# A change to a kernel

A Trainium2 kernel in raw Bass. Each change is traced through the code before it is run; then its result is given, and at the end why.

## The inputs

From the reference program:

~~~python
kernel_name = 'mk_perceiver_d1_seqx_r8_eab2a7'
~~~

The reference program's inputs, by name, type and shape:

~~~text
x: float32 [1, 128, 512]
ctx_4096: float32 [1, 2048, 512]
L0_attn_w_qkv: float32 [6144, 512]
L0_attn_w_dense: float32 [512, 4096]
L0_ffn_W_gate: float16 [1792, 512]
L0_ffn_W_up: float16 [1792, 512]
L0_ffn_W_down: float16 [512, 1792]
~~~

## The kernel

This version passes the check below. Parts that the changes do not touch are left out, as marked.

~~~python
from contextlib import ExitStack
import concourse.bass as bass
from concourse import mybir
ALU = mybir.AluOpType
ACT = mybir.ActivationFunctionType
AX_X = mybir.AxisListType.X
F32 = mybir.dt.float32
F32R = mybir.dt.float32r
F16 = mybir.dt.float16
BF16 = mybir.dt.bfloat16
U32 = mybir.dt.uint32
P = 128
TB = 4
RAW_SLOTS = 6
EARLY_SLOTS = 1
AHEAD = 4
WT_SLOTS = 12
TP_BANKS = 3
TURN_SLOTS = 4
TURN_LEAD, HIGH_LEAD, LOW_LEAD = 5, 4, 4
LOW_SHARE = 3
REFILL = 12
GATE_FROM, UP_FROM, DOWN_UNTIL = 1, 33, 3
GATE_EVERY, UP_EVERY, DOWN_EVERY = 3, 4, 2
ATT_SLOTS = 4
PROBS_BY, VALUES_BY = 3, 1
LEAD = 3
EPS = 1e-5
MASKED = -1e30
def plan_blocks(n_ctx, n_kv, n_q):
    blocks = [("ctx", i) for i in range(n_ctx)]
    others = [(kind, i) for i in range(n_kv) for kind in "kv"]
    assert len(others) == AHEAD
    for g in range(AHEAD):
        blocks += [others[g], ("q", g)]
    for g in range(AHEAD, n_q):
        blocks += [("dense", g - AHEAD), ("q", g)]
    return blocks + [("dense", g) for g in range(n_q - AHEAD, n_q)]
def perceiver_layer_kernel(nc: bass.Bass, x, ctx_in, w_qkv, w_dense, w_gate, w_up, w_down, out):
    _, S, D = x.shape
    SK = ctx_in.shape[1]
    HD = w_dense.shape[1]
    M = w_gate.shape[0]
    DH = 128
    KVD = (w_qkv.shape[0] - HD) // 2
    KVH = KVD // DH
    G = HD // KVD
    BW = TB * P
    assert S == P and D == BW and G == TB and SK % BW == 0 and M % (4 * 64) == 0
    SCALE = float(DH) ** -0.5
    NCTX, NKV, NQ = SK // BW, KVD // BW, HD // BW
    BLOCKS = plan_blocks(NCTX, NKV, NQ)
    NB = len(BLOCKS)
    EARLY_BLOCKS = RAW_SLOTS + EARLY_SLOTS
    NU = NB * TB
# ... lines 56 to 62 left out
    PC_IN = D // 4 // 64
    PC_DN = M // 4 // 64
    JG, JD = M // 32, D // 32
    NF = -(-PC_DN // 2)
    with ExitStack() as ctx:
        def sb(name, shape, dt=F32):
            return ctx.enter_context(nc.sbuf_tensor(name, shape, dt))
        def sem(name):
            return ctx.enter_context(nc.semaphore(name))
        raw = sb("raw", [P, RAW_SLOTS, TB, BW])
# ... lines 73 to 76 left out
        x_sb = sb("x_sb", [P, D])
        x1_sb = sb("x1_sb", [P, D])
        xn_sb = sb("xn_sb", [P, D])
        xT_hi = sb("xT_hi", [P, TB, P], F32R)
        xT_lo = sb("xT_lo", [P, TB, P], F32R)
        kT = sb("kT", [P, KVH, P])
        v_hi = sb("v_hi", [P, KVH, P], F32R)
        v_lo = sb("v_lo", [P, KVH, P], F32R)
        qk_sb = sb("qk_sb", [P, BW])
        qT = sb("qT", [P, G * P])
        p_sb = sb("p_sb", [P, G, P])
        pT_hi = sb("pT_hi", [P, G * P], F32R)
        pT_lo = sb("pT_lo", [P, G * P], F32R)
        aT_hi = sb("aT_hi", [P, ATT_SLOTS, G, P], F32R)
        aT_lo = sb("aT_lo", [P, ATT_SLOTS, G, P], F32R)
        ident = sb("ident", [P, P])
        ident_b = sb("ident_b", [P, P], BF16)
        mask = sb("mask", [P, G, P], BF16)
        stats = sb("stats", [P, 3, 2, 6])
        mv = sb("mv", [P, 3, 2])
        rstd = sb("rstd", [P, 3])
        var_eps = sb("var_eps", [P, 3])
        minus_half = sb("minus_half", [P, 1])
        x_max = sb("x_max", [P, NCTX])
        x_negmax = sb("x_negmax", [P, 2])
        x_sum = sb("x_sum", [P, NCTX])
        x_tot = sb("x_tot", [P, 2])
        s_max = sb("s_max", [P, NQ, G])
        s_negmax = sb("s_negmax", [P, NQ, G])
        s_sum = sb("s_sum", [P, NQ, G])
        s_inv = sb("s_inv", [P, NQ, G])
        flat = ffn_wt[:].rearrange("p a b -> p (a b)")
        xp_sb = flat[:, 0:SK].rearrange("p (b n) -> p b n", b=NCTX)
        xpT_sb = flat[:, SK:2 * SK].rearrange("p (b n) -> p b n", b=NCTX)
        early = flat[:, 2 * SK:2 * SK + EARLY_SLOTS * TB * BW].rearrange("p (s t n) -> p s t n", s=EARLY_SLOTS, t=TB)
        def raw_slot(b):
            if b < EARLY_BLOCKS:
                return b, (raw[:, b] if b < RAW_SLOTS else early[:, b - RAW_SLOTS]), None
            if b == NB - 1:
                return raw_slot(NB - 5)[0], raw[:, raw_slot(NB - 5)[0]], NB - 5
            s = (b - EARLY_BLOCKS) % RAW_SLOTS
            return s, raw[:, s], (b - EARLY_BLOCKS if b < EARLY_BLOCKS + RAW_SLOTS else b - RAW_SLOTS)
        def raw_count(b):
            before = raw_slot(b)[2]
            parts = 4 if by_dve[TB * b] else 0 if b == 0 else 1
            return 16 * parts + (0 if before is None else raw_count(before))
        GROW = M * 2
        area = raw[:].rearrange("p s t n -> p (s t n)")
        down_blocks = (NB - 7, NB - 6)
        down_at = raw_slot(down_blocks[0])[0] * TB * BW
        down_raw = area[:, down_at:down_at + GROW]
        x2_sb, out_sb = area[:, 0:D], area[:, D:2 * D]
        x3T_hi, x3T_lo = (area[:, n * D:n * D + D // 2].bitcast(F16).rearrange("p (c t) -> p c t", c=TB)
                          for n in (2, 3))
        silu_sb = [area[:, (4 + f) * D:(5 + f) * D] for f in range(NF)]
        h_sb = [area[:, (8 + f) * D:(9 + f) * D] for f in range(NF)]
        assert 12 * D <= down_at and raw_slot(down_blocks[1])[0] == raw_slot(down_blocks[0])[0] + 1
        assert 2 * PC_DN + 2 * NF <= 2 * WT_SLOTS and 2 * NF <= WT_SLOTS
        down_w = [wt_hi[:, k] if k < WT_SLOTS else wt_lo[:, 2 * NF + k - WT_SLOTS] for k in range(2 * PC_DN)]
        hT_hi, hT_lo = wt_lo[:, 0:NF], wt_lo[:, NF:2 * NF]
        bank = [ctx.enter_context(nc.psum_tensor(f"bank{i}", [P, BW], F32)) for i in range(8)]
        tp = bank[0:TP_BANKS]
        x_scores = bank[3:3 + NCTX]
        norm_bank = [[bank[7], bank[6]], [bank[5], bank[6]], [bank[5], bank[6]]]
        x_half = [bank[7][:, 0:D // 2], bank[3][:, 0:D // 2]]
        scores, xpose, att_out, dense = bank[4:8]
        dense_last = bank[3]
        def proj_bank(n):
            return dense if n % 2 == 0 and n < 2 * NKV + AHEAD else bank[3]
        raw_landed = [sem(f"raw_landed{i}") for i in range(EARLY_BLOCKS)]
        ctx0_landed = [sem(f"ctx0_landed{c}") for c in range(TB)]
        x_landed = sem("x_landed")
        ffn_landed = [sem(f"ffn_landed{i}") for i in range(3)]
        out_stored = sem("out_stored")
        consts_ready = sem("consts_ready")
        unit_transposed = sem("unit_transposed")
        unit_turned = sem("unit_turned")
        hi_ready = sem("hi_ready")
        turned_hi_ready = sem("turned_hi_ready")
        shared_lo_ready = sem("shared_lo_ready")
        lo_ready = sem("lo_ready")
        turned_lo_ready = sem("turned_lo_ready")
        unit_used = sem("unit_used")
        dense_half = sem("dense_half")
        var_ready = sem("var_ready")
        rstd_ready = sem("rstd_ready")
        norm_ready = sem("norm_ready")
        normT_ready = sem("normT_ready")
        xpose_ready = sem("xpose_ready")
        normT_hi_ready = sem("normT_hi_ready")
        normT_lo_ready = sem("normT_lo_ready")
        qkT_ready = sem("qkT_ready")
        x_negmax_ready = sem("x_negmax_ready")
        x_exp_ready = sem("x_exp_ready")
        x_pT_ready = sem("x_pT_ready")
        x_pT_copied = sem("x_pT_copied")
        x_pv_done = sem("x_pv_done")
        qk_copied = sem("qk_copied")
        v_hi_ready = sem("v_hi_ready")
        v_lo_ready = sem("v_lo_ready")
        scored = sem("scored")
        negmax_ready = sem("negmax_ready")
        exp_ready = sem("exp_ready")
        inv_ready = sem("inv_ready")
        probs_ready = sem("probs_ready")
        pT_ready = sem("pT_ready")
        pT_hi_ready = sem("pT_hi_ready")
        pT_lo_ready = sem("pT_lo_ready")
        att_ready = sem("att_ready")
        aT_hi_ready = sem("aT_hi_ready")
        aT_lo_ready = sem("aT_lo_ready")
        dve_done = sem("dve_done")
        ffn_wt_ready = [sem(f"ffn_wt_ready{i}") for i in range(3)]
        gate_ready = sem("gate_ready")
        up_ready = sem("up_ready")
        silu_ready = sem("silu_ready")
        h_ready = sem("h_ready")
        hT_ready = sem("hT_ready")
# ... lines 195 to 199 left out
        def block_src(kind, i):
            if kind == "dense":
                return w_dense[:, i * BW:(i + 1) * BW].rearrange("(t p) n -> p t n", p=P)
            return ctx_in[0][i * BW:(i + 1) * BW].rearrange("(t p) n -> p t n", p=P)
        def wait_lo(eng, u):
            signal = shared_lo_ready if shared[u] else turned_lo_ready if by_dve[u] else lo_ready
            eng.wait_ge(signal, nth_low[u] + 1)
        def quadrant_src(kind, i, q):
            rows = {"q": w_qkv[0:HD], "k": w_qkv[HD:HD + KVD], "v": w_qkv[HD + KVD:]}[kind]
            return rows[i * BW:(i + 1) * BW, q * P:(q + 1) * P].rearrange("(j b) d -> b j d", b=32)
        def wait_block_used(eng, b):
            if by_dve[TB * b]:
                eng.wait_ge(unit_turned, nth[TB * b + TB - 1] + 1)
            else:
                eng.wait_ge(unit_transposed, nth[TB * b + TB - 1] + 1)
# ... lines 215 to 221 left out
        PROJ = [k for k in BLOCKS if k[0] in "kvq"]
        QK = [k for k in PROJ if k[0] != "v"]
        COPY, XPOSE, SCORE, EXP, INVERSE, PROBS, VALUES = range(7)
# ... lines 225 to 240 left out
        X_AHEAD = NCTX * TB + TURN_SLOTS
        PV_AHEAD = NCTX * TB + WT_SLOTS
        STEPS = range(NCTX * TB, NU)
        AFTER_NORM = [0, NCTX]
        def ahead(step, lead):
            return max(step + lead + 1, PV_AHEAD + lead - HIGH_LEAD + (step - STEPS[0]) * REFILL // 16)
        def due(step, stage):
            return [k for k in PROJ if when.get((k, stage)) == step]
# ... lines 249 to 261 left out
            def load_ffn(w, i):
                pc = ffn_pc[w]
                dst = ffn_raw[w].bitcast(F16).rearrange("p (j d) -> p j d", j=ffn_j[w])
                src = ffn_dram[w][:, i * pc * 64:(i + 1) * pc * 64].rearrange("(j b) d -> b j d", b=32)
                sp.dma_start(dst[32 * i:32 * i + 32], src).then_inc(ffn_landed[w], 16)
# ... lines 267 to 300 left out
        CONSTS = 7
        @block.gpsimd
        def _(pool):
            def inverse_root(k):
                pool.wait_ge(var_ready, k + 1)
                nc.gpsimd.tensor_tensor(rstd[:, k:k + 1], var_eps[:, k:k + 1], minus_half[:],
                                        ALU.pow).then_inc(rstd_ready, 1)
# ... lines 308 to 318 left out
            def lows_to(n):
                for u in range(done[0], min(n, NU)):
                    if by_dve[u] and not shared[u]:
                        pool.wait_ge(turned_hi_ready, nth[u] + 1)
                        nc.gpsimd.tensor_tensor(wt_lo[:, u % WT_SLOTS, :], turned[:, nth[u] % TURN_SLOTS, :],
                                                wt_hi[:, u % WT_SLOTS, :].bitcast(F32),
                                                ALU.subtract).then_inc(turned_lo_ready, 1)
                done[0] = max(done[0], min(n, NU))
# ... lines 327 to 339 left out
        def _(pe):
            done = [0]
            def transposes_to(n):
                for u in range(done[0], min(n, NU)):
                    if by_dve[u]:
                        continue
                    b, c = divmod(u, TB)
                    slot, src, _ = raw_slot(b)
                    tp_bank = tp[nth[u] % TP_BANKS]
                    if b == 0:
                        pe.wait_ge(ctx0_landed[c], 16)
                    elif c == 0:
                        pe.wait_ge(raw_landed[slot], raw_count(b))
                    if nth[u] >= TP_BANKS:
                        wait_lo(pe, tp_units[nth[u] - TP_BANKS])
                    for t in range(TB):
                        last = nc.tensor.transpose(tp_bank[:, t * P:(t + 1) * P],
                                                   src[:, t, c * P:(c + 1) * P], ident[:])
                    last.then_inc(unit_transposed, 1)
                done[0] = max(done[0], min(n, NU))
            def transpose4(dst, tile_of, signal):
                for t in range(TB):
                    last = nc.tensor.transpose(dst[:, t * P:(t + 1) * P], tile_of(t), ident[:])
                last.then_inc(signal, 1)
            def transpose_norm(k):
                for n in range(2):
                    pe.wait_ge(norm_ready, 2 * k + n + 1)
                    for t in range(2):
                        last = nc.tensor.transpose(norm_bank[k][n][:, t * P:(t + 1) * P],
                                                   xn_sb[:, (2 * n + t) * P:(2 * n + t + 1) * P], ident[:])
                    last.then_inc(normT_ready, 1)
            def left(n):
                kind, i = PROJ[n]
                if kind == "v":
                    pe.wait_ge(v_lo_ready, i + 1)
                else:
                    pe.wait_ge(qk_copied, QK.index(PROJ[n]) + 1)
            def product(u):
                b, c = divmod(u, TB)
                kind, i = BLOCKS[b]
                first, final = c == 0, c == TB - 1
                if kind == "dense":
                    hi, lo, dst = aT_hi[:, i % ATT_SLOTS, c, :], aT_lo[:, i % ATT_SLOTS, c, :], dense
                    first, final = first and i == 0, final and i == NQ - 1
                    if c == 0:
                        pe.wait_ge(aT_lo_ready, i + 1)
                    if first:
                        left(2 * NKV + AHEAD - 2)
                elif kind == "ctx":
                    hi, lo, dst = xT_hi[:, c, :], xT_lo[:, c, :], x_scores[i]
                else:
                    n = PROJ.index((kind, i))
                    hi, lo, dst = xT_hi[:, c, :], xT_lo[:, c, :], proj_bank(n)
                    if c == 0 and n >= 2:
                        left(n - 1 if proj_bank(n) is proj_bank(n - 1) else n - 2)
                wait_lo(pe, u)
                w_hi, w_lo = wt_hi[:, u % WT_SLOTS, :], wt_lo[:, u % WT_SLOTS, :]
                if b in AFTER_NORM:
                    k = AFTER_NORM.index(b)
                    pe.wait_ge(normT_hi_ready, 2 * k + c // 2 + 1)
                    nc.tensor.matmul(dst[:], hi, w_hi, start=first, stop=False)
                    nc.tensor.matmul(dst[:], hi, w_lo, start=False, stop=False)
                    if c == TB - 1:
                        for t in range(TB):
                            pe.wait_ge(normT_lo_ready, 2 * k + t // 2 + 1)
                            w_hi = wt_hi[:, (u - c + t) % WT_SLOTS, :]
                            nc.tensor.matmul(dst[:], xT_lo[:, t, :], w_hi, start=False,
                                             stop=(t == TB - 1)).then_inc(unit_used, 1)
                elif b == NB - 1:
                    s = slice(0, BW // 2)
                    nc.tensor.matmul(dst[:, s], hi, w_hi[:, s], start=False, stop=False)
                    nc.tensor.matmul(dst[:, s], hi, w_lo[:, s], start=False, stop=False)
                    mm = nc.tensor.matmul(dst[:, s], lo, w_hi[:, s], start=False, stop=final)
                    if c == TB - 1:
                        mm.then_inc(dense_half, 1)
                        s = slice(BW // 2, BW)
                        for t in range(TB):
                            hi, lo = aT_hi[:, i % ATT_SLOTS, t, :], aT_lo[:, i % ATT_SLOTS, t, :]
                            w_hi, w_lo = wt_hi[:, (u - c + t) % WT_SLOTS, s], wt_lo[:, (u - c + t) % WT_SLOTS, s]
                            nc.tensor.matmul(dense_last[:, s], hi, w_hi, start=(t == 0), stop=False)
                            nc.tensor.matmul(dense_last[:, s], hi, w_lo, start=False, stop=False)
                            nc.tensor.matmul(dense_last[:, s], lo, w_hi, start=False,
                                             stop=(t == TB - 1)).then_inc(unit_used, 1)
                else:
                    nc.tensor.matmul(dst[:], hi, w_hi, start=first, stop=False)
                    nc.tensor.matmul(dst[:], hi, w_lo, start=False, stop=False)
                    nc.tensor.matmul(dst[:], lo, w_hi, start=False, stop=final).then_inc(unit_used, 1)
            pe.wait_ge(consts_ready, CONSTS)
            transposes_to(1)
            transpose_norm(0)
            for u in range(NCTX * TB):
                transposes_to(u + LEAD + 1)
                product(u)
            for b in range(NCTX):
                pe.wait_ge(x_exp_ready, b + 1)
                transpose4(x_scores[b], lambda t: xp_sb[:, b, t * P:(t + 1) * P], x_pT_ready)
            for b in range(NCTX):
                pe.wait_ge(x_pT_copied, b + 1)
                last = b == NCTX - 1
                for n, t in ([(n, t) for n in range(2) for t in range(TB)] if last else
                             [(n, t) for t in range(TB) for n in range(2)]):
                    mm = nc.tensor.matmul(x_half[n], xpT_sb[:, b, t * P:(t + 1) * P],
                                          raw[:, b, t, n * D // 2:(n + 1) * D // 2],
                                          start=(b == 0 and t == 0), stop=(last and t == TB - 1))
                    if t == TB - 1 and (last or n == 1):
                        mm.then_inc(x_pv_done, 1)
            transpose_norm(1)
            transposed = {"qk": 0, "probs": 0}
            def xpose_left():
                if transposed["qk"] > 0:
                    pe.wait_ge(qkT_ready, transposed["qk"])
                if transposed["probs"] > 0:
                    pe.wait_ge(pT_lo_ready, transposed["probs"])
            def transpose_qk(j):
                pe.wait_ge(qk_copied, j + 1)
                xpose_left()
                transposed["qk"] += 1
                transpose4(xpose, lambda t: qk_sb[:, t * P:(t + 1) * P], xpose_ready)
            def score(g):
                pe.wait_ge(qkT_ready, QK.index(("q", g)) + 1)
                if g >= 1:
                    pe.wait_ge(exp_ready, G * g)
                nc.tensor.matmul(scores[:], ident_b[:], mask[:].rearrange("p g t -> p (g t)"),
                                 start=True, stop=False)
                for h in range(G):
                    s = slice(h * P, (h + 1) * P)
                    mm = nc.tensor.matmul(scores[:, s], qT[:, s], kT[:, g, :], start=False, stop=(h == G - 1))
                mm.then_inc(scored, 1)
            def transpose_probs(g):
                pe.wait_ge(probs_ready, g + 1)
                xpose_left()
                transposed["probs"] += 1
                transpose4(xpose, lambda t: p_sb[:, t, :], pT_ready)
            def values(g):
                pe.wait_ge(pT_lo_ready, g + 1)
                if g % TB == 0:
                    pe.wait_ge(v_lo_ready, g // TB + 1)
                if g >= 1:
                    pe.wait_ge(aT_lo_ready, g)
                nc.tensor.matmul(att_out[:], v_hi[:, g, :], pT_hi[:], start=True, stop=False)
                nc.tensor.matmul(att_out[:], v_hi[:, g, :], pT_lo[:], start=False, stop=False)
                nc.tensor.matmul(att_out[:], v_lo[:, g, :], pT_hi[:], start=False, stop=True).then_inc(att_ready, 1)
            for step in STEPS:
                transposes_to(step + LEAD + 1)
# ... lines 484 to 498 left out
            def gate_up(f):
                n = 64 * groups[f]
                if f == 0:
                    for w in range(2):
                        pe.wait_ge(ffn_wt_ready[w], ffn_ops[w])
                if f == NF - 1:
                    pe.wait_ge(h_ready, 1)
                for w, dst, signal in ((0, gate_bank[f], gate_ready), (1, up_bank[f], up_ready)):
                    view = ffn_wt[:, ffn_place[w], :].bitcast(F16).rearrange("p (c i m h) -> p c i m h", c=PC_IN, i=4, h=2)
                    o = dst[:, 0:4 * n].rearrange("p (i m) -> p i m", i=4)
                    for part in (x3T_hi, x3T_lo):
                        for c in range(TB):
                            if f == 0 and w == 0:
                                pe.wait_ge(normT_hi_ready if part is x3T_hi else normT_lo_ready, 4 + c // 2 + 1)
                            mv_w = view[:, c // 2, :, 128 * f:128 * f + n, c % 2]
                            mm = nc.tensor.matmul(o, part[:, c, :], mv_w, start=(part is x3T_hi and c == 0),
                                                  stop=(part is x3T_lo and c == TB - 1))
                    mm.then_inc(signal, 1)
            def transpose_h(f):
                pe.wait_ge(h_ready, f + 1)
                if f >= 2:
                    pe.wait_ge(hT_lo_ready, f - 1)
                for t in range(2 * groups[f]):
                    last = nc.tensor.transpose(hT_bank[f][:, t * P:(t + 1) * P], h_sb[f][:, t * P:(t + 1) * P], ident[:])
                last.then_inc(hT_ready, 1)
            def down(f):
                pe.wait_ge(hT_lo_ready, f + 1)
                for t in range(2 * groups[f]):
                    k = 4 * f + t
                    pe.wait_ge(down_w_ready, k + 1)
                    nc.tensor.matmul(dense[:], hT_hi[:, f, t * P:(t + 1) * P], down_w[k], start=(k == 0), stop=False)
                    mm = nc.tensor.matmul(dense[:], hT_lo[:, f, t * P:(t + 1) * P], down_w[k], start=False,
                                          stop=(k == 2 * PC_DN - 1))
                if f == NF - 1:
                    mm.then_inc(down_done, 1)
            for f in range(NF + 2):
                if f < NF:
# ... lines 536 to 541 left out
        def _(act):
            done = [0]
            def high(u, src, signal):
                if u >= WT_SLOTS:
                    act.wait_ge(unit_used, u - WT_SLOTS + 1)
                nc.scalar.activation(wt_hi[:, u % WT_SLOTS, :], src, ACT.Copy).then_inc(signal, 1)
            def highs_to(n):
                for u in range(done[0], min(n, NU)):
                    if not by_dve[u]:
                        act.wait_ge(unit_transposed, nth[u] + 1)
                        high(u, tp[nth[u] % TP_BANKS][:], hi_ready)
                done[0] = max(done[0], min(n, NU))
            turns_done = [0]
            def turned_highs_to(n):
                for u in range(turns_done[0], min(n, NU)):
                    if by_dve[u]:
                        act.wait_ge(unit_turned, nth[u] + 1)
                        high(u, turned[:, nth[u] % TURN_SLOTS, :], turned_hi_ready)
                turns_done[0] = max(turns_done[0], min(n, NU))
            def norm_high(k, dst):
                for n in range(2):
                    act.wait_ge(normT_ready, 2 * k + n + 1)
                    nc.scalar.activation(dst[:, 2 * n:2 * n + 2, :].rearrange("p c t -> p (c t)"),
                                         norm_bank[k][n][:, 0:2 * P], ACT.Copy).then_inc(normT_hi_ready, 1)
            highs_to(1)
            norm_high(0, xT_hi)
            for u in range(NCTX * TB):
                highs_to(u + LEAD + 1)
            act.wait_ge(x_negmax_ready, 1)
            for b in range(NCTX):
                nc.scalar.activation(xp_sb[:, b, :], x_scores[b][:], ACT.Exp, bias=x_negmax[:, 0:1],
                                     accum_out=x_sum[:, b:b + 1]).then_inc(x_exp_ready, 1)
            turned_highs_to(PV_AHEAD)
            norm_high(1, xT_hi)
            for step in STEPS:
                for kind, i in due(step, COPY):
                    act.wait_ge(unit_used, last_unit[kind, i] + 1)
                    if PROJ[0] == (kind, i):
                        act.wait_ge(rstd_ready, 2)
                    src = proj_bank(PROJ.index((kind, i)))
                    if kind == "v":
                        nc.scalar.activation(v_hi[:, TB * i:TB * i + TB, :].rearrange("p h e -> p (h e)"), src[:],
                                             ACT.Copy, scale=rstd[:, 1:2]).then_inc(v_hi_ready, 1)
                    else:
                        j = QK.index((kind, i))
                        if j >= 1:
                            act.wait_ge(xpose_ready, j)
                        nc.scalar.activation(qk_sb[:], src[:], ACT.Copy, scale=rstd[:, 1:2]).then_inc(qk_copied, 1)
                highs_to(step + LEAD + 1)
                for kind, i in due(step, XPOSE):
                    if kind == "v":
                        continue
                    act.wait_ge(xpose_ready, QK.index((kind, i)) + 1)
                    if kind == "k":
                        dst = kT[:, TB * i:TB * i + TB, :].rearrange("p h t -> p (h t)")
                    else:
                        dst = qT[:]
                        if i >= 1:
                            act.wait_ge(scored, i)
                    nc.scalar.activation(dst, xpose[:], ACT.Copy).then_inc(qkT_ready, 1)
                for kind, i in due(step, EXP):
                    if kind != "q":
                        continue
                    act.wait_ge(negmax_ready, i + 1)
                    if i >= 1:
                        act.wait_ge(pT_ready, i)
                    for h in range(G):
                        nc.scalar.activation(p_sb[:, h, :], scores[:, h * P:(h + 1) * P], ACT.Exp,
                                             bias=s_negmax[:, i, h:h + 1], scale=SCALE,
                                             accum_out=s_sum[:, i, h:h + 1]).then_inc(exp_ready, 1)
                for kind, i in due(step, PROBS):
                    if kind != "q":
                        continue
                    act.wait_ge(pT_ready, i + 1)
                    if i >= 1:
                        act.wait_ge(att_ready, i)
                    nc.scalar.activation(pT_hi[:], xpose[:], ACT.Copy).then_inc(pT_hi_ready, 1)
                for kind, i in due(step, VALUES):
                    if kind != "q":
                        continue
                    act.wait_ge(att_ready, i + 1)
                    if i >= ATT_SLOTS:
                        act.wait_ge(unit_used, last_unit["dense", i - ATT_SLOTS] + 1)
                    nc.scalar.activation(aT_hi[:, i % ATT_SLOTS].rearrange("p h t -> p (h t)"), att_out[:],
                                         ACT.Copy).then_inc(aT_hi_ready, 1)
                turned_highs_to(ahead(step, HIGH_LEAD))
            act.wait_ge(unit_transposed, nth[NU - 1] + 1)
            norm_high(2, x3T_hi)
            act.wait_ge(ffn_wt_ready[2], ffn_ops[2])
            view = ffn_wt[:, ffn_place[2], :].bitcast(F16).rearrange("p (c n h) -> p c h n", c=PC_DN, h=2)
            def down_weights(k0, k1):
                for k in range(k0, min(k1, 2 * PC_DN)):
                    nc.scalar.activation(down_w[k], view[:, k // 2, k % 2, :], ACT.Copy).then_inc(down_w_ready, 1)
            down_weights(0, 7)
            for f in range(NF + 1):
                if f < NF:
                    n = 256 * groups[f]
                    act.wait_ge(gate_ready, f + 1)
                    nc.scalar.activation(silu_sb[f][:, 0:n], gate_bank[f][:, 0:n], ACT.Silu).then_inc(silu_ready, 1)
                if f >= 1:
                    n = 256 * groups[f - 1]
                    act.wait_ge(hT_ready, f)
                    nc.scalar.activation(hT_hi[:, f - 1, 0:n], hT_bank[f - 1][:, 0:n], ACT.Copy).then_inc(hT_hi_ready, 1)
                down_weights(7 + 3 * f, 10 + 3 * f)
        @block.vector
        def _(dve):
            chain = [0]
            def link(ins):
                chain[0] += 1
                ins.then_inc(dve_done, 1)
                dve.wait_ge(dve_done, chain[0])
            done = [0]
            turns_done = [0]
            def turns_to(n):
                for u in range(turns_done[0], min(n, NU)):
                    if not by_dve[u]:
                        continue
                    b, c = divmod(u, TB)
                    slot, src, _ = raw_slot(b)
                    if c == 0:
                        dve.wait_ge(raw_landed[slot], raw_count(b))
                    if nth[u] >= TURN_SLOTS:
                        wait_lo(dve, turned_units[nth[u] - TURN_SLOTS])
                    part = src.rearrange("p t n -> p (t n)").rearrange("p (j d) -> p j d", d=P)[:, :, 32 * c:32 * c + 32]
                    nc.vector.transpose(turned[:, nth[u] % TURN_SLOTS, :].rearrange("p (j b) -> p j b", b=32),
                                        part).then_inc(unit_turned, 1)
                turns_done[0] = max(turns_done[0], min(n, NU))
            def low(u, src):
                nc.vector.tensor_tensor(wt_lo[:, u % WT_SLOTS, :], src, wt_hi[:, u % WT_SLOTS, :].bitcast(F32),
                                        ALU.subtract).then_inc(shared_lo_ready if by_dve[u] else lo_ready, 1)
            def lows_to(n):
                for u in range(done[0], min(n, NU)):
                    if not by_dve[u]:
                        dve.wait_ge(hi_ready, nth[u] + 1)
                        low(u, tp[nth[u] % TP_BANKS][:])
                done[0] = max(done[0], min(n, NU))
            shared_done = [0]
            def shared_lows_to(n):
                for u in range(shared_done[0], min(n, NU)):
                    if shared[u]:
                        dve.wait_ge(turned_hi_ready, nth[u] + 1)
                        low(u, turned[:, nth[u] % TURN_SLOTS, :])
                shared_done[0] = max(shared_done[0], min(n, NU))
            def paired(v, c):
                return v.rearrange("p (i c a h) -> p c h i a", i=4, c=c, h=2)
            def chunked(v, c):
                return v.rearrange("p (c h i a) -> p c h i a", c=c, h=2, i=4)
            def half_stats(k, n, src):
                nc.vector.bn_stats(stats[:, k, n, :], src[:, n * D // 2:(n + 1) * D // 2]).then_inc(dve_done, 1)
                chain[0] += 1
            def variance(k):
                dve.wait_ge(dve_done, chain[0])
                link(nc.vector.bn_aggr(mv[:, k, :], stats[:, k, :, :]))
                nc.vector.tensor_scalar(var_eps[:, k:k + 1], mv[:, k, 1:2], EPS, None, ALU.add).then_inc(var_ready, 1)
            def norm(k, src):
                variance(k)
                dve.wait_ge(rstd_ready, k + 1)
                for n in range(2):
                    s = slice(n * D // 2, (n + 1) * D // 2)
                    dst, part = xn_sb[:, s], src[:, s]
                    if k == 2:
                        dst, part = chunked(xn_sb[:], PC_IN)[:, n], paired(src, PC_IN)[:, n]
                    nc.vector.tensor_scalar(dst, part, mv[:, k, 0:1], rstd[:, k:k + 1], ALU.subtract,
                                            ALU.mult).then_inc(norm_ready, 1)
            def norm_low(k, dst, hi):
                for n in range(2):
                    dve.wait_ge(normT_hi_ready, 2 * k + n + 1)
                    h = slice(2 * n, 2 * n + 2)
                    nc.vector.tensor_tensor(dst[:, h, :].rearrange("p c t -> p (c t)"), norm_bank[k][n][:, 0:2 * P],
                                            hi[:, h, :].rearrange("p c t -> p (c t)"),
                                            ALU.subtract).then_inc(normT_lo_ready, 1)
            def ffn_transpose(w, n):
                if n == 0:
                    dve.wait_ge(ffn_landed[w], 64)
                    if w >= 1:
                        dve.wait_ge(ffn_wt_ready[w - 1], ffn_ops[w - 1])
                j0, j1 = n * ffn_step_j[w], (n + 1) * ffn_step_j[w]
                pc = ffn_pc[w]
                src = ffn_raw[w].bitcast(U32)[:, j0 * pc * 32:j1 * pc * 32]
                dst = ffn_wt[:, ffn_place[w], :].bitcast(U32).rearrange("p (c j b) -> p j c b", c=pc, b=32)[:, j0:j1]
                nc.vector.transpose(dst, src.rearrange("p (j c a) -> p j c a", c=pc, a=32)).then_inc(ffn_wt_ready[w], 1)
            dve.wait_ge(x_landed, 16)
            for n in range(2):
                half_stats(0, n, x_sb)
            norm(0, x_sb[:])
            lows_to(1)
            norm_low(0, xT_lo, xT_hi[:].bitcast(F32))
            for u in range(NCTX * TB):
                lows_to(u + LEAD + 1)
                if u % TB == TB - 1:
                    b = u // TB
                    dve.wait_ge(unit_used, u + 1)
                    nc.vector.tensor_reduce(x_max[:, b:b + 1], x_scores[b][:], AX_X, ALU.max).then_inc(dve_done, 1)
                    chain[0] += 1
            dve.wait_ge(dve_done, chain[0])
            link(nc.vector.tensor_reduce(x_negmax[:, 1:2], x_max[:], AX_X, ALU.max))
            nc.vector.tensor_scalar(x_negmax[:, 0:1], x_negmax[:, 1:2], -1.0, None, ALU.mult).then_inc(x_negmax_ready, 1)
            turns_to(X_AHEAD)
            for b in range(NCTX):
                dve.wait_ge(x_pT_ready, b + 1)
                nc.vector.tensor_copy(xpT_sb[:, b, :], x_scores[b][:]).then_inc(x_pT_copied, 1)
            link(nc.vector.tensor_reduce(x_tot[:, 0:1], x_sum[:], AX_X, ALU.add))
            link(nc.vector.reciprocal(x_tot[:, 1:2], x_tot[:, 0:1]))
            for u in range(X_AHEAD, PV_AHEAD):
                shared_lows_to(u - TURN_SLOTS + 1)
                turns_to(u + 1)
            shared_lows_to(PV_AHEAD)
            for n in range(2):
                s = slice(n * D // 2, (n + 1) * D // 2)
                dve.wait_ge(x_pv_done, NCTX + n)
                link(nc.vector.scalar_tensor_tensor(out=x1_sb[:, s], in0=x_half[n], scalar=x_tot[:, 1:2],
                                                    in1=x_sb[:, s], op0=ALU.mult, op1=ALU.add))
                half_stats(1, n, x1_sb)
            dve.wait_ge(dve_done, chain[0])
            link(nc.vector.bn_aggr(mv[:, 1, :], stats[:, 1, :, :]))
            for n in range(2):
                nc.vector.tensor_scalar(xn_sb[:].rearrange("p (c i a) -> p c i a", c=TB, i=4)[:, 2 * n:2 * n + 2],
                                        x1_sb[:].rearrange("p (i c a) -> p c i a", i=4, c=TB)[:, 2 * n:2 * n + 2],
                                        mv[:, 1, 0:1], None, ALU.subtract).then_inc(norm_ready, 1)
            nc.vector.tensor_scalar(var_eps[:, 1:2], mv[:, 1, 1:2], EPS, None, ALU.add).then_inc(var_ready, 1)
            norm_low(1, xT_lo, xT_hi[:].bitcast(F32))
            for step in STEPS:
                lows_to(step + LEAD + 1)
                for kind, i in due(step, COPY):
                    if kind == "v":
                        dve.wait_ge(v_hi_ready, i + 1)
                        s = slice(TB * i, TB * i + TB)
                        nc.vector.scalar_tensor_tensor(
                            out=v_lo[:, s, :].rearrange("p h e -> p (h e)"),
                            in0=proj_bank(PROJ.index((kind, i)))[:], scalar=rstd[:, 1:2],
                            in1=v_hi[:, s, :].rearrange("p h e -> p (h e)").bitcast(F32),
                            op0=ALU.mult, op1=ALU.subtract).then_inc(v_lo_ready, 1)
                for kind, i in due(step, SCORE):
                    if kind != "q":
                        continue
                    dve.wait_ge(scored, i + 1)
                    link(nc.vector.tensor_reduce(s_max[:, i, :], scores[:].rearrange("p (g t) -> p g t", g=G),
                                                 AX_X, ALU.max))
                    nc.vector.tensor_scalar(s_negmax[:, i, :], s_max[:, i, :], -SCALE, None,
                                            ALU.mult).then_inc(negmax_ready, 1)
                if step in ffn_at:
                    ffn_transpose(*ffn_at[step])
                for kind, i in due(step, INVERSE):
                    if kind != "q":
                        continue
                    dve.wait_ge(exp_ready, G * (i + 1))
                    nc.vector.reciprocal(s_inv[:, i, :], s_sum[:, i, :]).then_inc(inv_ready, 1)
                for kind, i in due(step, PROBS):
                    if kind != "q":
                        continue
                    dve.wait_ge(pT_hi_ready, i + 1)
                    nc.vector.tensor_tensor(pT_lo[:], xpose[:], pT_hi[:].bitcast(F32), ALU.subtract)\
                        .then_inc(pT_lo_ready, 1)
                for kind, i in due(step, VALUES):
                    if kind != "q":
                        continue
                    dve.wait_ge(aT_hi_ready, i + 1)
                    nc.vector.tensor_tensor(aT_lo[:, i % ATT_SLOTS].rearrange("p h t -> p (h t)"), att_out[:],
                                            aT_hi[:, i % ATT_SLOTS].rearrange("p h t -> p (h t)").bitcast(F32),
# ... lines 801 to 803 left out
            s = slice(D // 2, D)
            dve.wait_ge(dense_half, 1)
            nc.vector.tensor_tensor(x2_sb, dense[:], x1_sb[:], ALU.add).then_inc(dve_done, 1)
            chain[0] += 1
            dve.wait_ge(dve_done, chain[0])
            half_stats(2, 0, x2_sb)
            dve.wait_ge(unit_used, NU)
            link(nc.vector.tensor_tensor(x2_sb[:, s], x2_sb[:, s], dense_last[:, s], ALU.add))
            half_stats(2, 1, x2_sb)
            norm(2, x2_sb)
            norm_low(2, x3T_lo, x3T_hi)
            for f in range(NF + 1):
                if f < NF:
                    n = 256 * groups[f]
                    dve.wait_ge(silu_ready, f + 1)
                    dve.wait_ge(up_ready, f + 1)
                    c = groups[f]
                    for k in range(c):
                        last = nc.vector.tensor_tensor(chunked(h_sb[f][:, 0:n], c)[:, k],
                                                       paired(up_bank[f][:, 0:n], c)[:, k],
                                                       paired(silu_sb[f][:, 0:n], c)[:, k], ALU.mult)
                    last.then_inc(h_ready, 1)
                if f >= 1:
                    n = 256 * groups[f - 1]
                    dve.wait_ge(hT_hi_ready, f)
                    nc.vector.tensor_tensor(hT_lo[:, f - 1, 0:n], hT_bank[f - 1][:, 0:n],
                                            hT_hi[:, f - 1, 0:n].bitcast(F32), ALU.subtract).then_inc(hT_lo_ready, 1)
            dve.wait_ge(down_done, 1)
            nc.vector.tensor_tensor(out_sb, dense[:], x2_sb, ALU.add).then_inc(result_ready, 1)
_INS = ["x", "ctx_4096", "L0_attn_w_qkv", "L0_attn_w_dense", "L0_ffn_W_gate", "L0_ffn_W_up", "L0_ffn_W_down"]
def kernel(**inputs):
# ... lines 835 to 839 left out
    for name in _INS:
        a = np.ascontiguousarray(inputs[name])
        arrays[f"in_{name}"] = a
        args.append(nc.dram_tensor(f"in_{name}", a.shape, mybir.dt.from_np(a.dtype), kind="ExternalInput").ap())
    out = nc.dram_tensor("out", inputs["x"].shape, F32, kind="ExternalOutput").ap()
# ... lines 845 to 848 left out
~~~

## The check

Each version is built for the chip and then run in the instruction-level simulator with its race detector on. The run must end, and the outputs must be finite and agree with the reference within bounds. A version can fail by a data race, a semaphore race, a deadlock, NaN or inf, wrong values, a read of memory that it has not written, or a refusal by the build. The simulator fills memory that was never written with NaN and refuses most reads of bytes that still belong to an earlier tile.

## Change 1, to the kernel above

~~~diff
--- before.py
+++ after.py
@@ -98,9 +98,12 @@
         var_eps = sb("var_eps", [P, 3])
         minus_half = sb("minus_half", [P, 1])
         x_max = sb("x_max", [P, NCTX])
+        x_runmax = sb("x_runmax", [P, 2])
         x_negmax = sb("x_negmax", [P, 2])
+        x_shrink = sb("x_shrink", [P, 1])
         x_sum = sb("x_sum", [P, NCTX])
         x_tot = sb("x_tot", [P, 2])
+        x_scale = sb("x_scale", [P, 2])
         s_max = sb("s_max", [P, NQ, G])
         s_negmax = sb("s_negmax", [P, NQ, G])
         s_sum = sb("s_sum", [P, NQ, G])
@@ -138,7 +141,7 @@
         tp = bank[0:TP_BANKS]
         x_scores = bank[3:3 + NCTX]
         norm_bank = [[bank[7], bank[6]], [bank[5], bank[6]], [bank[5], bank[6]]]
-        x_half = [bank[7][:, 0:D // 2], bank[3][:, 0:D // 2]]
+        x_early, x_late = bank[7], bank[3:5]
         scores, xpose, att_out, dense = bank[4:8]
         dense_last = bank[3]
         def proj_bank(n):
@@ -170,6 +173,8 @@
         x_exp_ready = sem("x_exp_ready")
         x_pT_ready = sem("x_pT_ready")
         x_pT_copied = sem("x_pT_copied")
+        x_last_copied = sem("x_last_copied")
+        x_shrink_ready = sem("x_shrink_ready")
         x_pv_done = sem("x_pv_done")
         qk_copied = sem("qk_copied")
         v_hi_ready = sem("v_hi_ready")
@@ -427,22 +432,33 @@
             pe.wait_ge(consts_ready, CONSTS)
             transposes_to(1)
             transpose_norm(0)
+            def transpose_x_probs(b):
+                pe.wait_ge(x_exp_ready, b + 1)
+                transpose4(x_scores[b], lambda t: xp_sb[:, b, t * P:(t + 1) * P], x_pT_ready)
+            def early_values(b):
+                pe.wait_ge(x_pT_copied, b + 1)
+                for t in range(TB):
+                    mm = nc.tensor.matmul(x_early[:], xpT_sb[:, b, t * P:(t + 1) * P], raw[:, b, t, :],
+                                          start=(b == 0 and t == 0), stop=(b == NCTX - 2 and t == TB - 1))
+                mm.then_inc(x_pv_done, 1)
+            def late_values(b):
+                pe.wait_ge(x_last_copied, 1)
+                for n in range(2):
+                    s = slice(n * D // 2, (n + 1) * D // 2)
+                    for t in range(TB):
+                        mm = nc.tensor.matmul(x_late[n][:, s], xpT_sb[:, b, t * P:(t + 1) * P], raw[:, b, t, s],
+                                              start=(t == 0), stop=(t == TB - 1))
+                    mm.then_inc(x_pv_done, 1)
             for u in range(NCTX * TB):
                 transposes_to(u + LEAD + 1)
                 product(u)
-            for b in range(NCTX):
-                pe.wait_ge(x_exp_ready, b + 1)
-                transpose4(x_scores[b], lambda t: xp_sb[:, b, t * P:(t + 1) * P], x_pT_ready)
-            for b in range(NCTX):
-                pe.wait_ge(x_pT_copied, b + 1)
-                last = b == NCTX - 1
-                for n, t in ([(n, t) for n in range(2) for t in range(TB)] if last else
-                             [(n, t) for t in range(TB) for n in range(2)]):
-                    mm = nc.tensor.matmul(x_half[n], xpT_sb[:, b, t * P:(t + 1) * P],
-                                          raw[:, b, t, n * D // 2:(n + 1) * D // 2],
-                                          start=(b == 0 and t == 0), stop=(last and t == TB - 1))
-                    if t == TB - 1 and (last or n == 1):
-                        mm.then_inc(x_pv_done, 1)
+                if u >= NCTX * TB - (NCTX - 1):
+                    transpose_x_probs(u - (NCTX * TB - (NCTX - 1)))
+            for b in range(NCTX - 2):
+                early_values(b)
+            transpose_x_probs(NCTX - 1)
+            early_values(NCTX - 2)
+            late_values(NCTX - 1)
             transpose_norm(1)
             transposed = {"qk": 0, "probs": 0}
             def xpose_left():
@@ -567,10 +583,19 @@
             norm_high(0, xT_hi)
             for u in range(NCTX * TB):
                 highs_to(u + LEAD + 1)
+            def x_exp(b, m):
+                nc.scalar.activation(xp_sb[:, b, :], x_scores[b][:], ACT.Exp, bias=x_negmax[:, m:m + 1],
+                                     accum_out=x_sum[:, b:b + 1]).then_inc(x_exp_ready, 1)
             act.wait_ge(x_negmax_ready, 1)
-            for b in range(NCTX):
-                nc.scalar.activation(xp_sb[:, b, :], x_scores[b][:], ACT.Exp, bias=x_negmax[:, 0:1],
-                                     accum_out=x_sum[:, b:b + 1]).then_inc(x_exp_ready, 1)
+            for b in range(NCTX - 1):
+                x_exp(b, 0)
+            for b in range(NCTX - 1):
+                act.wait_ge(x_pT_ready, b + 1)
+                nc.scalar.activation(xpT_sb[:, b, :], x_scores[b][:], ACT.Copy).then_inc(x_pT_copied, 1)
+            act.wait_ge(x_negmax_ready, 2)
+            x_exp(NCTX - 1, 1)
+            nc.scalar.activation(x_shrink[:], x_runmax[:, 0:1], ACT.Exp,
+                                 bias=x_negmax[:, 1:2]).then_inc(x_shrink_ready, 1)
             turned_highs_to(PV_AHEAD)
             norm_high(1, xT_hi)
             for step in STEPS:
@@ -733,24 +758,37 @@
                     dve.wait_ge(unit_used, u + 1)
                     nc.vector.tensor_reduce(x_max[:, b:b + 1], x_scores[b][:], AX_X, ALU.max).then_inc(dve_done, 1)
                     chain[0] += 1
-            dve.wait_ge(dve_done, chain[0])
-            link(nc.vector.tensor_reduce(x_negmax[:, 1:2], x_max[:], AX_X, ALU.max))
-            nc.vector.tensor_scalar(x_negmax[:, 0:1], x_negmax[:, 1:2], -1.0, None, ALU.mult).then_inc(x_negmax_ready, 1)
+                    if b < NCTX - 2:
+                        continue
+                    m = b - (NCTX - 2)
+                    dve.wait_ge(dve_done, chain[0])
+                    if m == 0:
+                        link(nc.vector.tensor_reduce(x_runmax[:, 0:1], x_max[:, 0:NCTX - 1], AX_X, ALU.max))
+                    else:
+                        link(nc.vector.tensor_tensor(x_runmax[:, 1:2], x_runmax[:, 0:1], x_max[:, b:b + 1], ALU.max))
+                    nc.vector.tensor_scalar(x_negmax[:, m:m + 1], x_runmax[:, m:m + 1], -1.0, None,
+                                            ALU.mult).then_inc(x_negmax_ready, 1)
             turns_to(X_AHEAD)
-            for b in range(NCTX):
-                dve.wait_ge(x_pT_ready, b + 1)
-                nc.vector.tensor_copy(xpT_sb[:, b, :], x_scores[b][:]).then_inc(x_pT_copied, 1)
-            link(nc.vector.tensor_reduce(x_tot[:, 0:1], x_sum[:], AX_X, ALU.add))
-            link(nc.vector.reciprocal(x_tot[:, 1:2], x_tot[:, 0:1]))
+            dve.wait_ge(x_pT_ready, NCTX)
+            nc.vector.tensor_copy(xpT_sb[:, NCTX - 1, :], x_scores[NCTX - 1][:]).then_inc(x_last_copied, 1)
+            link(nc.vector.tensor_reduce(x_tot[:, 0:1], x_sum[:, 0:NCTX - 1], AX_X, ALU.add))
+            dve.wait_ge(x_shrink_ready, 1)
+            link(nc.vector.scalar_tensor_tensor(out=x_tot[:, 1:2], in0=x_tot[:, 0:1], scalar=x_shrink[:],
+                                                in1=x_sum[:, NCTX - 1:NCTX], op0=ALU.mult, op1=ALU.add))
+            link(nc.vector.reciprocal(x_scale[:, 1:2], x_tot[:, 1:2]))
+            link(nc.vector.tensor_tensor(x_scale[:, 0:1], x_scale[:, 1:2], x_shrink[:], ALU.mult))
             for u in range(X_AHEAD, PV_AHEAD):
                 shared_lows_to(u - TURN_SLOTS + 1)
                 turns_to(u + 1)
             shared_lows_to(PV_AHEAD)
+            dve.wait_ge(x_pv_done, NCTX - 1)
+            link(nc.vector.scalar_tensor_tensor(out=x1_sb[:], in0=x_early[:], scalar=x_scale[:, 0:1],
+                                                in1=x_sb[:], op0=ALU.mult, op1=ALU.add))
             for n in range(2):
                 s = slice(n * D // 2, (n + 1) * D // 2)
                 dve.wait_ge(x_pv_done, NCTX + n)
-                link(nc.vector.scalar_tensor_tensor(out=x1_sb[:, s], in0=x_half[n], scalar=x_tot[:, 1:2],
-                                                    in1=x_sb[:, s], op0=ALU.mult, op1=ALU.add))
+                link(nc.vector.scalar_tensor_tensor(out=x1_sb[:, s], in0=x_late[n][:, s], scalar=x_scale[:, 1:2],
+                                                    in1=x1_sb[:, s], op0=ALU.mult, op1=ALU.add))
                 half_stats(1, n, x1_sb)
             dve.wait_ge(dve_done, chain[0])
             link(nc.vector.bn_aggr(mv[:, 1, :], stats[:, 1, :, :]))
~~~

### Trace

1. Hunks in order.
   - SBUF: `x_runmax` [P,2], `x_shrink` [P,1] and `x_scale` [P,2] are added, 20 bytes a partition before any padding.
   - PSUM names: `x_half` gives way to `x_early` = bank 7 and `x_late` = banks 3 and 4.
   - Semaphores: `x_last_copied` and `x_shrink_ready` are added.
   - PE: the transposes of probabilities 0..NCTX-2 move into the product loop. The values product splits into an early part (bank 7) and a late part (banks 3 and 4).
   - ACT: exponentials of all blocks but the last use `x_negmax[:, 0:1]`. ACT now copies those `xpT_sb` blocks, then does the last exponential and `x_shrink`.
   - DVE: there are two maxima, one copy, a combined denominator, and three combining instructions into `x1_sb`.

2. Sizes. D = BW = 512 and TB = 4. `x_scores = bank[3:3 + NCTX]` must avoid bank 7, so NCTX is at most 4; the trace uses 4. Then `x_scores` is banks 3 to 6, and there are 16 ctx units. The assertion `len(others) == AHEAD` gives NKV = 2, so units 16 to 27 are blocks k0, q0 and v0. The `by_dve` table is left out. However, `quadrant_src` serves q, k and v, `raw_count` gives 4 parts to a `by_dve` block, and `turns_to(X_AHEAD)` fills four turn slots for units 16 to 19. All this shows those units are turned by DVE.

3. Can PE block inside the product loop for ever? The transposes fall at u = 13, 14, 15 for b = 0, 1, 2.
   - At u = 13 PE waits for `x_exp_ready` 1. ACT must first finish `highs_to(19)`. Units 16 to 18 are skipped as turned, so unit 15 is the last, and PE transposed it at u = 12 by `transposes_to(16)`. That transpose waited for the lo of unit 12.
   - DVE makes lo 12 to 14 by its u = 11 trip, `lows_to(15)`, before its wait on `unit_used` 12. PE's transpose of unit 14 at u = 11 needs only lo 11.
   - DVE then reduces block 2 at u = 11 and raises `x_negmax_ready` to 1. Nothing there needs PE past product 11.
   - At u = 12 DVE makes lo 15, so products 13, 14 and 15 have their operands.

   No cycle arises in this part.

4. The rest of the exchange. ACT does three exponentials, then copy b waits for `x_pT_ready` b+1, reaching 3 after PE's u = 15. DVE waits for `unit_used` 16, reached by product(15), and raises `x_negmax_ready` to 2. PE does early values 0 and 1 on `x_pT_copied` 1 and 2, then waits for `x_exp_ready` 4, which ACT gives after its third copy and `x_negmax_ready` 2. DVE turns units 16 to 19 with no lo wait (nth below 4), then waits for `x_pT_ready` 4. Its copy raises `x_last_copied`, which late values wait for. `x_shrink_ready` follows on ACT without waiting for PE. `turned_highs_to(28)` then needs at most `unit_used` 16, already reached. The chain ends.

5. PSUM banks 3, 4 and 5: does a transpose overwrite scores still being read? `x_negmax_ready` 1 comes after `dve.wait_ge(dve_done, chain[0])`, so the DVE maxima of blocks 0 to 2 have completed; each exponential's completion gives `x_exp_ready`. PE waits for b+1 before overwriting. Product 14 then accumulates in bank 6 while bank 3 is being transposed or copied. The Trainium skill's PSUM page bars two engines from one bank and quadrant at once; different banks are clean.

6. Bank 6. Exponential 3 reads it only after `x_negmax_ready` 2, which follows `unit_used` 16 and the completed maximum. The transpose of block 3 waits for that exponential. DVE copies it after `x_pT_ready` 4. `transpose_norm(1)` writes bank 6 only after PE passed `x_last_copied` 1, so that reuse is ordered as well.

7. Bank 7. Its earlier readers are `norm_high(0)` and `norm_low(0)`; product(3) waited for both normT_lo counts before going on. Early accumulation starts at b = 0, t = 0 and stops at b = 2, t = 3, with no other group in that bank between. DVE reads it after `x_pv_done` 3, exactly three early increments. The next write is proj bank 0 at unit 16, after `transpose_norm(1)` waited for `norm_ready` 3, which the DVE issues after the linked x1 results.

8. Banks 3 and 4 for late values. Their last readers are ACT copies 0 and 1, covered by `early_values(2)` waiting for `x_pT_copied` 3. Late n = 0 writes bank 3 columns 0:256 and raises 4; n = 1 writes bank 4 columns 256:512 and raises 5. DVE waits for `NCTX + n` = 4, then 5, and reads only the finished bank. Each group clears its own bank with `start=(t == 0)`. The split across two banks keeps DVE's read off the bank PE is writing.

9. Do unseen waiters on `x_pv_done` change meaning? The SP refill lines are left out. Old counts were 1, 2, 3 for blocks 0 to 2 and 4, 5 for the last block's halves. The new counts are the same for the same raw blocks. An unseen wait on `x_pT_copied` would now meet 3 rather than 4; none is printed apart from PE's.

10. Semaphore separation. `x_pT_copied` now has ACT alone as its source and `x_last_copied` has DVE alone; no threshold can be met by a different engine's increment.

11. New small operands. `x_runmax[:, 0:1]` is linked before use by `tensor_scalar`, by the later maximum, and by ACT's shrink through `x_negmax_ready`. The later maximum reads `x_max[:, 3:4]` after the chain wait. `x_sum[:, 0:3]` and column 3 are complete through x_exp_ready 4, PE, and x_pT_ready 4. `x_tot[:, 0:1]`, `x_tot[:, 1:2]` and `x_scale[:, 1:2]` are each linked before their reader. The skill's VectorE page warns that same-engine read-after-write needs a semaphore; `link` supplies it. Column 0 of `x_scale` is linked too.

12. Arithmetic. Early terms are exp(s - m0), late terms exp(s - m1), with m1 the maximum over all four. `x_shrink` = exp(m0 - m1), at most 1. Denominator = early sum × shrink + late sum. Scales are shrink/denominator for early and 1/denominator for late. x1 = early part + x, then late part + x1. That equals the former softmax product, and nothing overflows.

13. Operand legality. Each `scalar_tensor_tensor` has one PSUM input, plus SBUF `in1` and SBUF scalar. The early matmul has 512 fp32 columns, exactly one 2 KiB bank and within the 512 moving limit. ACT reads PSUM and writes SBUF fp32. In-place x1 uses identical slices, after the linked early write; the following `half_stats` is after a link. Twenty bytes of growth needs no sum.

14. `xp_sb` and `xpT_sb` live in `ffn_wt`. Each block has one writer and PE's read waits for it; later FFN transposes on DVE come after its wait for `x_pv_done` 5, by which all PE reads of that area are done.

15. Forecast. No fault was found. The riskiest access is the late product's write into banks 3 and 4; the line `pe.wait_ge(x_pT_copied, b + 1)` with b = 2 in `early_values` closes it. The remaining doubt is in the left-out SP and Pool lines and the `by_dve` table. The version is expected to pass.

Verdict before the run: it passes the check (chance of passing: 88 in 100).

### Result

The version passed the check. It also gave the right result on a Trainium2 chip.

## Why change 1 passed

A near version failed with a data race:

~~~text
PsumBankConflict: PSUM bank conflict (core 0): DVE READ(bank3) and the earlier PE WRITE(bank3) both use PSUM bank 3, partitions 0-31, and nothing orders them: the earlier instruction is PE instruction #152 and engine DVE is only synchronized with PE instructions through #148.
Prior Instruction I-471 :  PE Matmult out=[dt.float32@bank3_set+256:[[512, 128], [1, 256]]] in=[dt.float32@raw_set+7936:[[12288, 128], [1, 256]], dt.float32@ffn_wt_set+3968:[[10752, 128], [1, 128]]] start_tensor_calc=False stop_tensor_calc=True tile_size=(128, 128) tile_position=(0, 0)  update:S[x_pv_done]++1
[cut]
~~~

From that version to this one:

~~~diff
--- before.py
+++ after.py
@@ -142,5 +142,5 @@
         x_scores = bank[3:3 + NCTX]
         norm_bank = [[bank[7], bank[6]], [bank[5], bank[6]], [bank[5], bank[6]]]
-        x_early, x_late = bank[7], bank[3]
+        x_early, x_late = bank[7], bank[3:5]
         scores, xpose, att_out, dense = bank[4:8]
         dense_last = bank[3]
@@ -447,5 +447,5 @@
                     s = slice(n * D // 2, (n + 1) * D // 2)
                     for t in range(TB):
-                        mm = nc.tensor.matmul(x_late[:, s], xpT_sb[:, b, t * P:(t + 1) * P], raw[:, b, t, s],
+                        mm = nc.tensor.matmul(x_late[n][:, s], xpT_sb[:, b, t * P:(t + 1) * P], raw[:, b, t, s],
                                               start=(t == 0), stop=(t == TB - 1))
                     mm.then_inc(x_pv_done, 1)
@@ -788,5 +788,5 @@
                 s = slice(n * D // 2, (n + 1) * D // 2)
                 dve.wait_ge(x_pv_done, NCTX + n)
-                link(nc.vector.scalar_tensor_tensor(out=x1_sb[:, s], in0=x_late[:, s], scalar=x_scale[:, 1:2],
+                link(nc.vector.scalar_tensor_tensor(out=x1_sb[:, s], in0=x_late[n][:, s], scalar=x_scale[:, 1:2],
                                                     in1=x1_sb[:, s], op0=ALU.mult, op1=ALU.add))
                 half_stats(1, n, x1_sb)
~~~

The easiest place to break is the overlap of the last context block's two halves. `late_values` raises `x_pv_done` after n = 0. DVE waits only for `NCTX + n`, so it can read half 0 while PE multiplies half 1. `x_early, x_late = bank[7], bank[3:5]` puts half 0 in bank 3 and half 1 in bank 4, so the two engines use different banks.

The near version kept both halves in bank 3 as disjoint columns. Its message fits: the PE output at `bank3_set+256` is half 1. `raw_set+7936` is 3·2048 + 3·512 + 256, that is b = 3, t = 3, n = 1. DVE was synchronized through #148, and the conflicting write is #152. The gap is the four matmuls of half 1, so the DVE read is likely the half-0 `scalar_tensor_tensor`; the message does not name its columns.

The deciding rule is in the Trainium skill's PSUM page: two engines on one bank and quadrant at once collide, even at disjoint columns. The message reports the same for partitions 0-31. The earlier kernel was protected by separate banks too: `x_half` used banks 7 and 3.

Bank 4's previous reader, ACT's copy of block 1, is covered by `early_values` waiting for `x_pT_copied` 3 at b = 2.

The trace in hindsight. Step 8 decided it: it runs the `x_pv_done` counts 4 and 5 and says the split across two banks "keeps DVE's read off the bank PE is writing", which is what the near version lacked. Step 15 named an older-reader hazard on the same banks as the riskiest; the near version shows the half-to-half overlap was the sharper one.

Step 13 is false in its wording: the `scalar_tensor_tensor` into `x_tot[:, 1:2]` has no PSUM input, since `x_tot`, `x_shrink` and `x_sum` are all in SBUF, and ACT's `x_shrink` activation also reads SBUF, not PSUM. The limit it checked, at most one PSUM tensor input, still holds, so the verdict is unaffected. Step 2 assumed four context blocks; the near message's b = 3 as the last block agrees. Step 2's claim that units 16 to 27 are turned by DVE rests on the left-out `by_dve`, and step 9 on left-out SP lines. The pass settles, for the check, the doubt about those lines; the chip run gave the right result too.

To carry over. When a change lets one engine read a finished part of a PSUM result while PE still produces the next part, check that the parts lie in different banks (or quadrants); disjoint columns of one bank are not enough.
